# A change to a kernel

A Trainium2 kernel in raw Bass. Each change is traced through the code before it is run; then its result is given, and at the end why.

## The inputs

From the reference program:

~~~python
kernel_name = 'mk_hybrid_d1_jaxref_r8_f5af06'
~~~

The reference program's inputs, by name, type and shape:

~~~text
L0_attn_a_x: float32 [8, 512, 128]
L0_attn_a_norm_w: float32 [128]
L0_attn_a_Wq: float32 [128, 128]
L0_attn_a_Wk: float32 [128, 128]
L0_attn_a_Wv: float32 [128, 128]
L0_attn_a_Wqf: float32 [8, 16]
L0_attn_a_Wkf: float32 [8, 16]
L0_attn_a_Wout: float32 [256, 128]
L0_attn_b_xk: float32 [4, 128, 128]
L0_attn_b_xv: float32 [4, 128, 128]
L0_attn_b_time_decay: float32 [128, 1]
L0_attn_b_time_first: float32 [128, 1]
L0_attn_b_time_mix_k: float32 [1, 1, 128]
L0_attn_b_time_mix_v: float32 [1, 1, 128]
L0_attn_b_time_mix_r: float32 [1, 1, 128]
L0_attn_b_Wk: float32 [128, 128]
L0_attn_b_Wv: float32 [128, 128]
L0_attn_b_Wr: float32 [128, 128]
L0_attn_b_Wo: float32 [128, 128]
L0_ffn_router_w: float32 [128, 8]
L0_ffn_router_b: float32 [8]
L0_ffn_w1: float32 [8, 128, 1024]
L0_ffn_w2: float32 [8, 512, 128]
~~~

## The kernel

This version passes the check below. Parts that the changes do not touch are left out, as marked.

~~~python
import concourse.bass as bass
from concourse import mybir
from contextlib import ExitStack
F32 = mybir.dt.float32
BF16 = mybir.dt.bfloat16
I32 = mybir.dt.int32
U32 = mybir.dt.uint32
ALU = mybir.AluOpType
ACT = mybir.ActivationFunctionType
AX = mybir.AxisListType
P = 128
B = 8
T = 512
TPB = T // P
NT = B * TPB
H = 16
HD = P // H
FEAT = 16
WIN = 64
NW = T // WIN
NP = H // 2
PARTS = 3
# ... lines 23 to 28 stand in the diff
ROW = P + 1
SLOTS = NT + E - 1
EPS_LN = 1e-5
EPS_RMS = 1e-6
EPS_LIN = 1e-6
EPS_RWKV = 1e-8
K_CLAMP = 60.0
PRODUCTS = [(0, 0), (0, 1), (0, 2), (1, 0), (1, 1), (2, 0)]
class Chain:
    def __init__(self, engine, sem):
        self.engine, self.sem, self.base, self.n = engine, sem, 0, 0
    def at(self, base):
        self.base, self.n = base, 0
    def link(self, ins):
        self.n += 1
        ins.then_inc(self.sem, 1)
        self.engine.wait_ge(self.sem, self.base + self.n)
# ... lines 46 to 55 left out
def build(nc, x_in, norm_w, Wq, Wk, Wv, Wqf, Wkf, Wout, xk_in, xv_in, time_decay, time_first,
# ... lines 57 to 59 left out
    xn_dram = {name: nc.dram_tensor(f"{name}_xn_dram", (NT * P, ROW), F32).ap() for name in ("ffn1", "ffn2")}
    y_dram = nc.dram_tensor("y_dram", ((NT + SLOTS) * P, P), F32).ap()
    with ExitStack() as ctx:
        def sb(name, shape, dt=F32):
            return ctx.enter_context(nc.sbuf_tensor(name, shape, dt))
        X = sb("X", [P, NT, P])
        ident = sb("ident", [P, P])
        identb = sb("identb", [P, P], BF16)
        mv = sb("mv", [P, NT, 2])
        rstd = sb("rstd", [P, NT])
        stats = sb("stats", [P, NT, 6])
        half = sb("half", [P, NT])
        tokens = sb("tokens", [P, SLOTS, 2], U32)
        expert = sb("expert", [1, SLOTS], I32)
        pmax = sb("pmax", [P, NT])
        build_attention(nc, x_tiles, norm_w, Wq, Wk, Wv, Wqf, Wkf, Wout, X, ident, identb, mv, rstd, stats, half)
        w1s = sb("w1s", [P, E, 2, FFN])
        w2s = sb("w2s", [P, E, KF, P])
        xn = sb("xn", [P, NT, ROW])
        yg = sb("yg", [P, NT, P])
        first = (w1, w2, w1s, w2s)
        for name in ("ffn1", "ffn2"):
            build_route(nc, name, X, xn, ident, mv, rstd, stats, half, router_w, router_b, tokens, expert,
                        pmax, xn_dram[name], first)
            build_experts(nc, name, ident, w1s, w2s, expert, tokens, xn_dram[name], y_dram)
            if name == "ffn1":
                build_rwkv(nc, X, yg, y_dram, xn, ident, mv, rstd, stats, half, time_decay, time_first, mix_k, mix_v, mix_r,
                           Wk_b, Wv_b, Wr_b, Wo_b)
# ... lines 88 to 94 stand in the diff
    opening = [("feat", 0, 0, 0), ("kweight", 0, 0, 0), ("turn", 0, 0, 0), ("k2weight", 0, 0, 0), ("proj", 0, 0, 0),
               ("proj", 0, 1, 0), ("turn", 1, 0, 0), ("proj", 0, 2, 0), ("proj", 1, 0, 0), ("proj", 1, 1, 0),
               ("proj", 1, 2, 0), ("v", 0, 0, 0)]
    jobs = [(*job, k % 6) for k, job in enumerate(opening)]
    side = [4]
    def extra(kind, b, n):
        jobs.append((kind, b, n, 0, side[0]))
        side[0] = 9 - side[0]
    for b in range(B):
# ... lines 104 to 121 stand in the diff
                    extra("v", b + 1, 0)
            if n == 5 and behind:
                extra("back", b - 1, 0)
# ... lines 125 to 133 stand in the diff
    for kind, count in (("norm", 4), ("back", 2), ("out", 1)):
        for n in range(count):
            extra(kind, B - 1, n)
    return jobs
def build_attention(nc, x_tiles, norm_w, Wq, Wk, Wv, Wqf, Wkf, Wout, X, ident, identb, mv, rstd, stats, half):
    LIN = [[(0, 0)], [(1, 0)], [(2, 0), (3, 2 * P)]]
# ... lines 140 to 143 left out
    SUM = 16
    GROUPS = [(0, 4), (4, 8), (8, 16), (16, 24), (24, 32)]
    group_of = [next(g for g, (lo, hi) in enumerate(GROUPS) if b * TPB < hi) for b in range(B)]
    jobs = plan()
    parts_dram = nc.dram_tensor("parts_dram", (3, B, len(PRODUCTS), P, T), BF16).ap()
    negmax_dram = nc.dram_tensor("negmax_dram", (B, NP * NW, PARTS * P), BF16).ap()
    with ExitStack() as ctx:
        def sb(name, shape, dt=F32):
            return ctx.enter_context(nc.sbuf_tensor(name, shape, dt))
        def sem(name):
            return ctx.enter_context(nc.semaphore(name))
        def both(name):
            return [sem(name + "_even"), sem(name + "_odd")]
        sc = ctx.enter_context(nc.psum_tensor("scores", [P, 6, T], F32))
        acc = ctx.enter_context(nc.psum_tensor("acc", [P, 2, T], F32))
        qs = [sb(f"qs{u}", [P, NP, T], BF16) for u in range(2)]
        ks = [sb(f"ks{u}", [P, WIN + NP * T], BF16) for u in range(2)]
# ... lines 161 to 185 left out
        gain, shift = sb("gain", [P, NT]), sb("shift", [P, NT])
        x_in_s, w_in_s, wo_s = [sem(f"x_loaded{g}") for g in range(len(GROUPS))], sem("w_loaded"), sem("wout_loaded")
        const_s, pads_s, vpad_s, maskq_s = sem("consts"), sem("pads_ready"), both("vpad_zeroed"), sem("maskq_ready")
        pch, vch = sem("pool_steps"), sem("dve_steps")
        stat_s, scale_s, resid_s = sem("stats_done"), sem("scales_done"), sem("residual_ready")
        weights_s, feat_s, wkpT_s, wk2_s = sem("weights_ready_q"), sem("feat_done"), sem("wkpT_ready"), sem("wk2_ready")
        feat_ps, wkpT_ps, wk2_ps = sem("feat_psum"), sem("wkpT_psum"), sem("wk2_psum")
        hn_s, hnT_s, hT_s = sem("hn_ready"), sem("hnT_psum"), sem("hT_ready")
        proj_s, v_s = sem("proj_psum"), sem("v_psum")
        part1_s, rest_s, parts_s = sem("first_part"), sem("rest_ready"), sem("parts_ready")
        vready, vmoved = sem("v_spread"), sem("v_moved")
        stored, q_loaded, k_loaded, k2_loaded = (both(n) for n in ("parts_stored", "q_loaded", "k_loaded", "k2_loaded"))
        nm_stored, nm_loaded = both("negmax_stored"), both("negmax_loaded")
        masked_s = sem("lin_masked")
        mjob, tjob, ujob, njob, bjob, ojob = (sem(n) for n in (
            "max_scores", "negmax_transposed", "unit_scores", "sums_transposed", "y_transposed", "out_ready"))
        maxed, split_s, exped, normed, backed, added = (sem(n) for n in (
            "max_done", "negmax_split", "weights_ready", "normalised", "yT_ready", "out_added"))
        pv_s, copied = sem("unit_summed"), sem("sums_copied")
        pe_go, sp_go = sem("pe_goes"), sem("sp_goes")
# ... lines 206 to 212 left out
        def masks(b, n):
            return 2 * (b * NL + n) + 2
# ... lines 215 to 217 left out
        def _(sp):
            def load_x(g):
                lo, hi = GROUPS[g]
                sp.dma_start(X[:, lo:hi, :], x_tiles[:, lo:hi, :]).then_inc(x_in_s[g], 16)
            def store(b, n, part):
                u = b % 2
                for m, (kp, qp) in enumerate(PRODUCTS):
                    if (qp if n == 0 else kp) == part:
                        sp.dma_start(parts_dram[n, b, m], parts[:, u, n, part]).then_inc(stored[u], 16)
# ... lines 227 to 236 left out
                for part in range(1, PARTS):
                    store(b, 2, part)
            def load(b, n, dst, loaded):
                src = parts_dram[n, b].rearrange("m (d x h) t -> x (m d) (h t)", x=2, h=NP)
                for hh in range(2):
                    rows = slice(hh * HALF, hh * HALF + ROWS)
# ... lines 243 to 251 stand in the diff
                load(b, 2, lambda rows: k2s[u][rows, :, :].rearrange("r h t -> r (h t)"), k2_loaded)
            def negmax(b):
                u = b % 2
                sp.wait_ge(split_s, b + 1)
                sp.dma_start(negmax_dram[b], nm[:, u].rearrange("k c q -> k (c q)")).then_inc(nm_stored[u], 16)
                sp.wait_ge(nm_stored[u], 16 * (b // 2 + 1))
                rows = negmax_dram[b].rearrange("(h k) (c f q) -> h f c k q", h=2, f=2, q=WIN)
                for hh in range(2):
                    lo = HALF * hh + ROWS
                    for f in range(2):
                        sp.dma_start(qs[u][lo:lo + PARTS, :, :].rearrange("c m (w f q) -> c f (m w) q", f=2, q=WIN)[:, f],
# ... lines 263 to 269 left out
                sp.dma_start(wkfT[:], Wkf.rearrange("d f -> f d")).then_inc(w_in_s, 16)
            for g in range(1, len(GROUPS)):
                load_x(g)
            for y in range(2):
                for g in range(4):
                    lo = 64 * y + SUM * g
# ... lines 276 to 290 stand in the diff
                    store_all(b + 2)
                    sp.wait_ge(stored[b % 2], SPLIT * (b // 2 + 2))
# ... lines 293 to 299 stand in the diff
            def scales(g):
                part = slice(*GROUPS[g])
                pool.wait_ge(stat_s, g + 1)
                ch.link(nc.gpsimd.tensor_scalar(t1[:, part], mv[:, part, 1], EPS_LN, None, ALU.add))
                ch.link(nc.gpsimd.tensor_tensor(rstd[:, part], t1[:, part], half[:, part], ALU.pow))
                ch.link(nc.gpsimd.tensor_tensor(t1[:, part], rstd[:, part], rstd[:, part], ALU.mult))
                ch.link(nc.gpsimd.tensor_tensor(t1[:, part], t1[:, part], mv[:, part, 1], ALU.mult))
                ch.link(nc.gpsimd.tensor_scalar(t1[:, part], t1[:, part], EPS_RMS, None, ALU.add))
                ch.link(nc.gpsimd.tensor_tensor(r2[:, part], t1[:, part], half[:, part], ALU.pow))
                nc.gpsimd.tensor_tensor(hs[:, part], rstd[:, part], r2[:, part], ALU.mult).then_inc(scale_s, 1)
            nc.gpsimd.memset(half[:], -0.5)
            ch.link(nc.gpsimd.memset(same[:], 0.0))
            ch.link(nc.gpsimd.memset(ident[:], 0.0))
            nc.gpsimd.affine_select(out=ident[:], in_=ident[:], compare_op=ALU.not_equal, fill=1.0,
# ... lines 314 to 317 left out
            ch.link(nc.gpsimd.tensor_copy(identb[:], ident[:]))
            nc.gpsimd.memset(hT[:, :, 0:WIN], 0.0).then_inc(const_s, 1)
            scales(0)
            scales(1)
            scales(2)
            ch.link(nc.gpsimd.memset(maskq[:], 0.0))
            for lo in (0, WIN):
                m = maskq[lo:lo + WIN, :, :]
                ch.link(nc.gpsimd.affine_select(out=m, in_=m, compare_op=ALU.is_ge, fill=NEG, base=0,
                                                pattern=[[0, NW], [1, P]], channel_multiplier=-1))
                ch.link(nc.gpsimd.affine_select(out=m, in_=m, compare_op=ALU.is_ge, fill=NEG, base=WIN,
                                                pattern=[[0, NW], [-1, P]], channel_multiplier=1))
            nc.gpsimd.memset(maskq[:, 0, 0:WIN], NEG).then_inc(maskq_s, 1)
            ch.link(nc.gpsimd.memset(vpad[1][:], 0.0))
# ... lines 332 to 348 stand in the diff
                    pool.sem_inc(vmoved, 1)
                if kind == "unit" and n < NL:
                    pool.wait_ge(exped, scores_read(b, n, a))
                    for kc, col in LIN[n % len(LIN)]:
                        m = prob[:, n % RP, a, :].rearrange("p (h n) -> p h n", h=2)[:, :, col:col + P]
# ... lines 354 to 359 stand in the diff
                        r = nc.gpsimd.tensor_scalar(X[:, t, :], X[:, t, :], gain[:, t:t + 1], shift[:, t:t + 1],
                                                    ALU.mult, ALU.add)
                    r.then_inc(resid_s, 1)
        @block.scalar
        def _(act):
            for kind, b, n, a, slot in jobs:
                u = b % 2
                ps = sc[:, slot, :]
                if kind == "kweight":
                    act.wait_ge(wkpT_ps, 1)
                    nc.scalar.activation(wkpT[:], ps[:, 0:P], ACT.Copy).then_inc(wkpT_s, 1)
                if kind == "k2weight":
                    act.wait_ge(wk2_ps, 1)
                    nc.scalar.activation(wk2[:], ps[:, 0:P], ACT.Copy).then_inc(wk2_s, 1)
                if kind == "turn":
# ... lines 375 to 377 left out
                    nc.scalar.activation(hT[:, u, WIN:], ps[:, 0:T], ACT.Copy).then_inc(hT_s, 1)
                if kind == "proj":
                    act.wait_ge(proj_s, 3 * b + n + 1)
                    if b >= 2 and n == 0:
                        act.wait_ge(stored[u], SPLIT * (b // 2))
                    nc.scalar.activation(parts[:, u, n, 0, :], ps, ACT.Copy).then_inc(part1_s, 1)
                if kind == "v":
                    act.wait_ge(v_s, b + 1)
                    act.wait_ge(vpad_s[u], 2)
                    if b >= 2:
                        act.wait_ge(pv_s, (b - 1) * NU)
                    for s in range(2):
                        nc.scalar.activation(values(u, 1, s), ps[:, 0:T].rearrange("p (t h s d) -> p s t h d", t=TPB, s=2, d=HD)[:, s],
                                             ACT.Copy).then_inc(vready, 1)
                if kind == "back":
                    act.wait_ge(bjob, 2 * b + n + 1)
                    nc.scalar.activation(yT[:, n, :], ps, ACT.Copy).then_inc(backed, 1)
# ... lines 395 to 407 left out
        def _(dve):
            V = nc.vector
            ch = Chain(dve, vch)
            def statistics(g):
                lo, hi = GROUPS[g]
# ... lines 413 to 416 left out
                for t in range(lo, hi):
                    last = V.bn_aggr(mv[:, t, :], stats[:, t, :])
                last.then_inc(stat_s, 1)
            def tokens_in(b):
# ... lines 421 to 423 left out
                for t in range(TPB):
                    k = b * TPB + t
                    h = V.tensor_scalar(hn[:, b % 2, t, :], X[:, k, :], mv[:, k, 0:1], hs[:, k:k + 1], ALU.subtract,
                                        ALU.mult)
                h.then_inc(hn_s, 1)
            def copy_sums(b, c):
                last = (NL // 2 - 1, NL - 1, NL + 1, NU - 1)[c]
                dve.wait_ge(pv_s, unit_no(b, last) + 1)
                V.tensor_copy(sums_sb[:, c // 2, c % 2, :], acc[:, c % 2, :]).then_inc(copied, 1)
            copy_at = {}
# ... lines 434 to 440 stand in the diff
                V.tensor_scalar(dst[:].rearrange("p (d h) -> p h d", h=H), w[:].rearrange("p (h d) -> p h d", d=HD),
                                nw[:], None, ALU.mult)
            V.tensor_scalar(wv[:], wv[:], nw[:], None, ALU.mult)
            V.tensor_copy(qrep[:], wqfT[:].unsqueeze(2).broadcast_to([FEAT, HD, H]))
            V.tensor_copy(krep[:], wkfT[:].unsqueeze(2).broadcast_to([FEAT, HD, H])).then_inc(weights_s, 1)
            statistics(1)
            for kind, b, n, a, slot in jobs:
                u = b % 2
                ps = sc[:, slot, :]
                if kind == "feat":
                    dve.wait_ge(const_s, 1)
                    dve.wait_ge(feat_ps, 1)
                    V.tensor_tensor(feat[:].rearrange("p (d h) -> p d h", h=H), ps[:, 0:P].rearrange("p (d h) -> p d h", h=H),
                                    same[:].unsqueeze(1).broadcast_to([P, HD, H]), ALU.mult).then_inc(feat_s, 1)
# ... lines 455 to 457 left out
                if kind == "proj":
                    dve.wait_ge(part1_s, 3 * b + n + 1)
                    ch.link(V.tensor_tensor(rem[:, n], ps, parts[:, u, n, 0, :], ALU.subtract))
                    V.sem_inc(rest_s, 1)
                    ch.link(V.tensor_copy(parts[:, u, n, 1, :], rem[:, n]))
# ... lines 463 to 475 stand in the diff
                if kind == "negmax":
                    dve.wait_ge(tjob, b + 1)
                    tr = ps[0:NP * NW, 0:P]
                    ch.link(V.tensor_copy(nm[:, u, 0, :], tr))
                    ch.link(V.tensor_tensor(nr[:], tr, nm[:, u, 0, :], ALU.subtract))
                    ch.link(V.tensor_copy(nm[:, u, 1, :], nr[:]))
                    V.tensor_tensor(nm[:, u, 2, :], nr[:], nm[:, u, 1, :], ALU.subtract).then_inc(split_s, 1)
                if kind == "norm":
# ... lines 484 to 486 left out
                    ch.link(V.tensor_scalar(den[:, g], s[:, :, HD], EPS_LIN if n < 2 else 0.0, None, ALU.add))
                    ch.link(V.reciprocal(rden[:, g], den[:, g]))
                    V.tensor_tensor(ytok[:, n // 2, half_t * g:half_t * g + half_t].rearrange("p t (h d) -> p (t h) d", d=HD),
                                    s[:, :, 0:HD], rden[:, g].unsqueeze(2).broadcast_to([P, half_t * H, HD]),
                                    ALU.mult).then_inc(normed, 1)
                if kind == "out":
# ... lines 493 to 495 left out
                    V.tensor_tensor(x, ps[:, 0:T], x, ALU.add).then_inc(added, 1)
# ... lines 497 to 509 left out
        def _(pe):
            free = [None] * 6
            def take(bank, banks, reader, value):
                for used in {free[k] for k in range(bank, bank + banks)} - {None}:
                    pe.wait_ge(*used)
                    pe.sem_inc(pe_go, 1)
# ... lines 516 to 518 left out
            def lin_scores(u, j, part, a, slot):
                p = j + 4 * a
                for kc, col in LIN[part]:
                    for hh in range(2):
                        rows = slice(HALF * hh, HALF * hh + ROWS)
                        mm = nc.tensor.matmul(sc[:, slot + hh, col:col + T - P * kc], k2s[u][rows, p, P * kc:P * kc + P],
                                              qs[u][rows, p, P * kc:], start=True, stop=True)
                return mm
            def win_scores(u, j, a, slot):
# ... lines 528 to 533 left out
                for w in range(NW):
                    for hh in range(2):
                        rows = slice(HALF * hh, HALF * hh + ROWS + PARTS)
                        mm = nc.tensor.matmul(sc[:, slot + hh, WIN * w:WIN * w + WIN], ks[u][rows, T * p + WIN * w:T * p + WIN * w + P],
# ... lines 538 to 540 left out
            def max_scores(u, m, slot):
# ... lines 542 to 546 left out
                for wq in range(NW // 2):
                    for hh, f in tiles:
                        rows = slice(HALF * hh, HALF * hh + ROWS)
                        w = 2 * wq + f
                        mm = nc.tensor.matmul(sc[half_of(f), slot + hh, P * wq:P * wq + P],
# ... lines 552 to 555 left out
            def sums(u, n):
# ... lines 557 to 563 left out
                for x, (w, col, width, at) in enumerate(todo):
                    for a in range(2):
                        for hh in range(2):
                            g = a + 2 * hh
                            mm = nc.tensor.matmul(acc[32 * g:32 * g + 32, j // 2, col:col + width],
# ... lines 569 to 571 left out
            def unit_sums(b, n):
# ... lines 573 to 575 left out
                if n in opens and 4 * b + opens.index(n) >= 2:
                    pe.wait_ge(copied, 4 * b + opens.index(n) - 1)
                if n == NL:
                    pe.wait_ge(vmoved, b + 1)
                if n < NL:
                    pe.wait_ge(masked_s, masks(b, n))
# ... lines 582 to 584 left out
            for kind, b, n, a, slot in jobs:
# ... lines 586 to 591 left out
                if kind == "kweight":
                    take(slot, 1, wkpT_s, 1)
                    pe.wait_ge(const_s, 1)
                    nc.tensor.transpose(sc[:, slot, 0:P], wkp[:], ident[:]).then_inc(wkpT_ps, 1)
# ... lines 596 to 600 left out
                if kind == "turn":
                    take(slot, 1, hT_s, b + 1)
                    pe.wait_ge(hn_s, b + 1)
                    for t in range(TPB):
                        tr = nc.tensor.transpose(sc[:, slot, P * t:P * t + P], hn[:, u, t, :], ident[:])
                    tr.then_inc(hnT_s, 1)
# ... lines 607 to 613 left out
                if kind == "v":
                    take(slot, 1, vready, 2 * b + 2)
                    for t in range(TPB):
                        mm = nc.tensor.matmul(sc[:, slot, P * t:P * t + P], hT[:, u, WIN + P * t:WIN + P * t + P], wv[:],
# ... lines 618 to 655 left out
                if kind == "norm":
                    take(slot, 1, normed, 4 * b + n + 1)
                    pe.wait_ge(copied, 4 * b + 2 * (n // 2) + 2)
                    for k in range(TPB // 2):
                        t = TPB // 2 * (n % 2) + k
                        for y in range(2):
                            tr = nc.tensor.transpose(sc[:, slot, P * (2 * k + y):P * (2 * k + y) + P],
                                                     sums_sb[:, n // 2, y, P * t:P * t + P], ident[:])
                    tr.then_inc(njob, 1)
                if kind == "back":
                    take(slot, 1, backed, 2 * b + n + 1)
                    pe.wait_ge(normed, 4 * b + 2 * n + 2)
                    for t in range(TPB):
                        tr = nc.tensor.transpose(sc[:, slot, P * t:P * t + P], ytok[:, n, t, :], ident[:])
                    tr.then_inc(bjob, 1)
                if kind == "out":
# ... lines 672 to 676 left out
                    for t in range(TPB):
                        for k in range(2):
                            mm = nc.tensor.matmul(sc[:, slot, P * t:P * t + P], yT[:, k, P * t:P * t + P], wo[:, k, :],
                                                  start=k == 0, stop=k == 1)
                    mm.then_inc(ojob, 1)
def normalise_tokens(nc, dve, ch, X, xn, stats, mv, rstd, stat_s, scale_s, xn_s, ready=None):
# ... lines 683 to 699 left out
def build_route(nc, name, X, xn, ident, mv, rstd, stats, half, router_w, router_b, tokens, expert,
                pmax, xn_dram, weights):
    with ExitStack() as ctx:
        def sb(n, shape, dt=F32):
            return ctx.enter_context(nc.sbuf_tensor(f"{name}_{n}", shape, dt))
        def sem(n):
            return ctx.enter_context(nc.semaphore(f"{name}_{n}"))
        trp = ctx.enter_context(nc.psum_tensor(f"{name}_trp", [P, 2, T], F32))
        logit_ps = ctx.enter_context(nc.psum_tensor(f"{name}_logit_ps", [P, NT, E], F32))
        cnt_ps = ctx.enter_context(nc.psum_tensor(f"{name}_cnt_ps", [P, 2, 512], F32))
        token_ps = ctx.enter_context(nc.psum_tensor(f"{name}_token_ps", [P, 3, SLOTS], F32))
        xT = sb("xT", [P, 2, T])
# ... lines 712 to 717 left out
        before, oneb = sb("before", [P, P], BF16), sb("oneb", [P, P], BF16)
# ... lines 719 to 721 left out
        steps = sb("steps", [P, NT])
# ... lines 723 to 733 left out
        r_in, w_in, stat_s, scale_s, xn_s, tr_s, xT_s, logit_s = (sem(n) for n in (
# ... lines 735 to 738 left out
        const_s, pch, vch, shift_s, exp_s, hot_s, cnt_s = (sem(n) for n in (
# ... lines 740 to 742 left out
        def _(sp):
            sp.dma_start(rw[:], router_w).then_inc(r_in, 16)
            sp.dma_start(rb[:], router_b.partition_broadcast(P)).then_inc(r_in, 16)
            if weights:
                w1, w2, w1s, w2s = weights
# ... lines 748 to 754 left out
            if weights:
                sp.wait_ge(w_in, 32 * E)
# ... lines 757 to 778 left out
        def _(act):
            for b in range(B):
                act.wait_ge(tr_s, b + 1)
                if b >= 2:
                    act.wait_ge(logit_s, b - 1)
                nc.scalar.activation(xT[:, b % 2, :], trp[:, b % 2, :], ACT.Copy).then_inc(xT_s, 1)
# ... lines 785 to 788 left out
            nc.scalar.activation(intile[:, :, 1, :], intile[:, :, 2, :], ACT.Copy, scale=part[:]).then_inc(lane_s, 1)
        @block.tensor
        def _(pe):
            pe.wait_ge(r_in, 32)
            for b in range(B + 1):
                if b < B:
                    pe.wait_ge(xn_s, b + 1)
                    if b >= 2:
                        pe.wait_ge(xT_s, b - 1)
                    for t in range(TPB):
                        tr = nc.tensor.transpose(trp[:, b % 2, P * t:P * t + P], xn[:, TPB * b + t, 0:P], ident[:])
                    tr.then_inc(tr_s, 1)
                if b:
                    pe.wait_ge(xT_s, b)
                    for t in range(TPB):
                        mm = nc.tensor.matmul(logit_ps[:, TPB * (b - 1) + t, :], xT[:, (b - 1) % 2, P * t:P * t + P],
                                              rw[:], start=True, stop=True)
                    mm.then_inc(logit_s, 1)
# ... lines 807 to 809 left out
            nc.tensor.matmul(cnt_ps[:, 0, 0:E * NT], before[:], h, start=True, stop=True).then_inc(cnt_s, 1)
            nc.tensor.matmul(cnt_ps[:, 1, 0:E * NT], oneb[:], h, start=True, stop=True).then_inc(cnt_s, 1)
            pe.wait_ge(tile_s, 2)
            pe.wait_ge(lane_s, 1)
            for t in range(NT):
                if t % TPB == 0:
                    pe.wait_ge(tile_s, 3 + t // TPB)
                mm = nc.tensor.matmul(token_ps[:].rearrange("p a s -> p (a s)"), atlane[:, t, :],
                                      intile[:, t, :, :].rearrange("p a s -> p (a s)"), start=t == 0, stop=t == NT - 1)
            mm.then_inc(token_s, 1)
        @block.vector
        def _(dve):
# ... lines 822 to 864 left out
            V.tensor_tensor(intile[:, :, 2, :], reached[:, :, 0:SLOTS], reached[:, :, 1:], ALU.subtract).then_inc(tile_s, 1)
            dve.wait_ge(tile_s, 1)
            V.tensor_tensor(intile[:, :, 0, :], intile[:, :, 2, :], tileno[:].unsqueeze(2).broadcast_to([P, NT, SLOTS]),
                            ALU.mult).then_inc(tile_s, 1)
            ch.link(V.tensor_reduce(lane[:], reached[:], AX.X, ALU.add))
            ch.link(V.scalar_tensor_tensor(lane[:], lane[:], -float(P), slotf[:], ALU.mult, ALU.add))
            for t in range(NT):
                at = V.tensor_scalar(atlane[:, t, :], lanes[:], lane[:, t:t + 1], None, ALU.is_equal)
                if t % TPB == TPB - 1:
                    at.then_inc(tile_s, 1)
            dve.wait_ge(pch, 2)
            ch.link(V.tensor_tensor(ended[:], slotno[:].unsqueeze(2).broadcast_to([1, SLOTS, E]),
                                    end[0:1, :].unsqueeze(1).broadcast_to([1, SLOTS, E]), ALU.is_ge))
            ch.link(V.tensor_reduce(past[:], ended[:], AX.X, ALU.add))
            ch.link(V.tensor_scalar(past[:], past[:], float(E - 1), None, ALU.min))
            ch.link(V.tensor_copy(expert[:], past[:]))
            dve.wait_ge(token_s, 1)
            ch.link(V.tensor_copy(found[:], token_ps[:]))
            ch.link(V.scalar_tensor_tensor(token[:], found[:, 0, :], float(P), found[:, 1, :], ALU.mult, ALU.add))
            V.tensor_copy(tokens[:, :, 0], token[:])
            ch.link(V.scalar_tensor_tensor(back[:], found[:, 2, :], -1.0, spare[:], ALU.add, ALU.mult))
            V.tensor_tensor(tokens[:, :, 1], token[:], back[:], ALU.subtract)
# ... lines 887 to 893 stand in the diff
        sems = []
        def sem(n):
            sems.append(nc.alloc_semaphore(f"{name}_{n}"))
            return sems[-1]
        ctx.callback(nc.all_engine_barrier)
        ctx.callback(nc.clear_and_free_semaphores, sems)
        up = ctx.enter_context(nc.psum_tensor(f"{name}_up", [P, 2, 2, FFN], F32))
        hid_ps = ctx.enter_context(nc.psum_tensor(f"{name}_hid_ps", [P, KF, P], F32))
# ... lines 902 to 1039 stand in the diff
        got = [ctx.enter_context(nc.semaphore(f"{name}_gathered{q}")) for q in range(NT // Q)]
        add_s, out_s = (ctx.enter_context(nc.semaphore(f"{name}_{n}")) for n in ("added", "out_stored"))
        block = ctx.enter_context(nc.Block())
        @block.sync
        def _(sp):
            for q in range(NT // Q):
                sp.dma_start(yg[:, Q * q:Q * q + Q, :],
                             y_dram[Q * P * q:Q * P * (q + 1), :].rearrange("(t p) d -> p t d", p=P)).then_inc(got[q], 16)
            for q in range(NT // Q):
                sp.wait_ge(add_s, q + 1)
                sp.dma_start(out_tiles[:, Q * q:Q * q + Q, :], X[:, Q * q:Q * q + Q, :]).then_inc(out_s, 16)
            sp.wait_ge(out_s, 16 * (NT // Q))
        @block.vector
        def _(dve):
            for q in range(NT // Q):
                dve.wait_ge(got[q], 16)
                x = X[:, Q * q:Q * q + Q, :]
                nc.vector.tensor_tensor(x, x, yg[:, Q * q:Q * q + Q, :], ALU.add).then_inc(add_s, 1)
def build_rwkv(nc, X, yg, y_dram, xn, ident, mv, rstd, stats, half, time_decay, time_first, mix_k, mix_v, mix_r,
# ... lines 1059 to 1067 left out
    with ExitStack() as ctx:
        def sb(n, shape, dt=F32):
            return ctx.enter_context(nc.sbuf_tensor(f"rwkv_{n}", shape, dt))
        sems = []
        def sem(n):
            sems.append(nc.alloc_semaphore(f"rwkv_{n}"))
            return sems[-1]
        ctx.callback(nc.all_engine_barrier)
        ctx.callback(nc.clear_and_free_semaphores, sems)
        ps = ctx.enter_context(nc.psum_tensor("rwkv_ps", [P, 2, 3, T], F32))
        ops = ctx.enter_context(nc.psum_tensor("rwkv_out", [P, 2, T], F32))
# ... lines 1079 to 1085 left out
        xT = sb("xT", [P, B, 1 + T])
# ... lines 1087 to 1090 left out
        w_in, tr_s, w_s, stat_s, scale_s, xn_s, xtr_s, xT_s = (sem(n) for n in (
            "loaded", "w_transposed", "w_ready", "stats_done", "scales_done", "xn_ready", "x_transposed",
            "xT_ready"))
        got = [sem(f"gathered{q}") for q in range(LN)]
        k_s, v_s, r_s, kmin_s, kc_s, er_s, er1_s, kv_s, fkc_s, fkv_s, sk_s, sv_s, num_s, dr_s, rd_s, o_s, out_s, add_s, x_s = (
            sem(n) for n in ("k_psum", "v_psum", "r_psum", "k_clamped", "k_exp", "r_exp", "r_exp_plus_one", "kv_ready",
                             "first_k", "first_kv", "k_scanned", "kv_scanned", "numerator", "denominator", "reciprocal", "o_ready", "out_psum", "added",
                             "experts_added"))
        pch, vch, ach, lam_s = (sem(n) for n in ("pool_steps", "dve_steps", "act_steps", "lam_ready"))
        pool_go = sem("pool_goes")
        block = ctx.enter_context(nc.Block())
        @block.sync
        def _(sp):
            for q in range(LN):
                sp.dma_start(yg[:, LNT * q:LNT * q + LNT, :],
                             y_dram[LNT * P * q:LNT * P * (q + 1), :].rearrange("(t p) d -> p t d", p=P)).then_inc(got[q], 16)
# ... lines 1107 to 1113 left out
        def _(pool):
            ch = Chain(pool, pch)
            for q in range(LN + 1):
                if q < LN:
                    pool.wait_ge(got[q], 16)
                    x = X[:, LNT * q:LNT * q + LNT, :]
                    nc.gpsimd.tensor_tensor(x, x, yg[:, LNT * q:LNT * q + LNT, :], ALU.add).then_inc(x_s, 1)
# ... lines 1121 to 1124 left out
            def output(b, u):
                pool.wait_ge(rd_s, b + 1)
                pool.sem_inc(pool_go, 1)
                nc.gpsimd.tensor_tensor(o[:, u, :], num[:, u, :], rd[:, u, :], ALU.mult).then_inc(o_s, 1)
            def body(b, k, u, first, last):
# ... lines 1130 to 1134 left out
                pool.sem_inc(pool_go, 1)
                ch.link(nc.gpsimd.tensor_tensor(dn[:, u, :], fkc[:, u, :], sk[:, u, 0:T], ALU.add))
                pool.sem_inc(pool_go, 1)
# ... lines 1138 to 1141 left out
                pool.sem_inc(pool_go, 1)
                nc.gpsimd.tensor_tensor(dr[:, u, :], dn[:, u, :], er1[:, u, :], ALU.mult).then_inc(dr_s, 1)
# ... lines 1144 to 1147 left out
                pool.sem_inc(pool_go, 1)
                nc.gpsimd.tensor_tensor(num[:, u, :], fkv[:, u, :], sv[:, u, 0:T], ALU.add).then_inc(num_s, 1)
# ... lines 1150 to 1155 left out
        def _(act):
# ... lines 1157 to 1161 left out
            for b in range(B):
                act.wait_ge(xtr_s, b + 1)
                nc.scalar.activation(xT[:, b, 1:], ops[:, b % 2, :], ACT.Copy).then_inc(xT_s, 1)
            act.wait_ge(lam_s, 2)
            def body(b, k, u, first, last):
# ... lines 1167 to 1173 left out
                nc.scalar.activation(fkc[:, u, :], kc[:, u, :], ACT.Copy, scale=etf[:]).then_inc(fkc_s, 1)
# ... lines 1175 to 1184 left out
        def _(pe):
            pe.wait_ge(w_in, 16 * 9)
            for k in range(4):
                tr = nc.tensor.transpose(ps[:, 0, 0, P * k:P * k + P], wraw[:, k, :], ident[:])
            tr.then_inc(tr_s, 1)
            for b in range(B):
# ... lines 1191 to 1193 left out
                for t in range(TPB):
                    tr = nc.tensor.transpose(ops[:, b % 2, P * t:P * t + P], xn[:, TPB * b + t, 0:P], ident[:])
# ... lines 1196 to 1202 left out
            def body(b, k, u, first, last):
# ... lines 1204 to 1210 left out
                for t in range(TPB):
                    mm = nc.tensor.matmul(ops[:, u, P * t:P * t + P], o[:, u, P * t:P * t + P], wT[:, 3, :],
# ... lines 1213 to 1270 left out
def kernel(**inputs):
# ... lines 1272 to 1277 left out
    for name in _INS:
        a = _np.ascontiguousarray(inputs[name])
        arrays[f"in_{name}_dram"] = a
        args.append(nc.dram_tensor(f"in_{name}_dram", a.shape, _mybir.dt.from_np(a.dtype), kind="ExternalInput").ap())
# ... lines 1282 to 1285 left out
~~~

## The check

Each version is built for the chip and then run in the instruction-level simulator with its race detector on. The run must end, and the outputs must be finite and agree with the reference within bounds. A version can fail by a data race, a semaphore race, a deadlock, NaN or inf, wrong values, a read of memory that it has not written, or a refusal by the build. The simulator fills memory that was never written with NaN and refuses most reads of bytes that still belong to an earlier tile.

## Change 1, to the kernel above

~~~diff
--- before.py
+++ after.py
@@ -23,6 +23,7 @@
 ROWS = 6 * HD
 HALF = 64
 NEG = -1.0e30
+SLOTSC = 3
 E = 8
 FFN = 512
 KF = FFN // P
@@ -88,7 +89,7 @@
             else:
                 build_combine(nc, name, X, yg, y_dram, out_tiles)
             first = None
-LOADED = 16 * 2
+LOADED = 16 * 4
 SPLIT = 16 * 18
 def plan():
     LIN_UNITS, UNITS = 12, 16
@@ -104,18 +105,18 @@
         behind, after, ahead = b > 0, b + 1 < B, b + 2 < B
         for n in range(UNITS):
             jobs += [("unit", b, n, 0, 0), ("unit", b, n, 1, 2)]
-            if n == 0:
-                if behind:
-                    extra("negmax", b, 0)
-                if ahead:
-                    extra("turn", b + 2, 0)
+            late = 0 if behind else 1
+            if n == 0 and behind:
+                extra("negmax", b, 0)
+            if n == late and ahead:
+                extra("turn", b + 2, 0)
             if n in (1, 3) and behind:
                 for half in range(2):
                     extra("norm", b - 1, n - 1 + half)
-            if n == 2 and ahead:
+            if n == 2 + late and ahead:
                 extra("proj", b + 2, 0)
                 extra("proj", b + 2, 1)
-            if n == 4:
+            if n == 4 + late:
                 if ahead:
                     extra("proj", b + 2, 2)
                 if after:
@@ -125,9 +126,9 @@
                 extra("back", b - 1, 1)
             if n == 7 and behind:
                 extra("out", b - 1, 0)
-            if b == 0 and 4 <= n < 8:
-                jobs += [("max", 0, 2 * n - 8, 0, 4), ("max", 0, 2 * n - 7, 0, 4)]
-            if b == 0 and n == 8:
+            if b == 0 and 2 <= n < 10:
+                jobs.append(("max", 0, n - 2, 0, 4))
+            if b == 0 and n == 10:
                 extra("negmax", 0, 0)
             if n >= 8 and after:
                 jobs.append(("max", b + 1, n - 8, 0, 4))
@@ -243,9 +244,11 @@
                     sp.dma_start(dst(rows), src[hh]).then_inc(loaded[b % 2], 16)
                     if b >= 2:
                         sp.wait_ge(loaded[b % 2], LOADED * (b // 2) + 16 * hh + 16)
-            def load_qk(b):
+            def load_q(b):
                 u = b % 2
                 load(b, 0, lambda rows: qs[u][rows, :, :].rearrange("r h t -> r (h t)"), q_loaded)
+            def load_k(b):
+                u = b % 2
                 load(b, 1, lambda rows: ks[u][rows, WIN:], k_loaded)
             def load_k2(b):
                 u = b % 2
@@ -276,15 +279,20 @@
                     sp.dma_start(wo[lo:lo + SUM, :, :], Wout.rearrange("(k g y r) n -> g y r k n", k=2, g=4, y=2)[g, y])\
                         .then_inc(wo_s, 16)
             store_all(0)
-            sp.wait_ge(pads_s, 1)
             sp.wait_ge(stored[0], SPLIT)
             load_k2(0)
-            load_qk(0)
+            load_q(0)
+            sp.wait_ge(k2_loaded[0], LOADED)
+            sp.wait_ge(q_loaded[0], LOADED)
+            sp.wait_ge(pads_s, 1)
+            load_k(0)
             sp.wait_ge(k_loaded[0], LOADED)
             store_all(1)
             sp.wait_ge(stored[1], SPLIT)
             load_k2(1)
-            load_qk(1)
+            load_q(1)
+            sp.wait_ge(pads_s, 2)
+            load_k(1)
             for b in range(B):
                 negmax(b)
                 if b + 2 < B:
@@ -293,7 +301,8 @@
                     sp.wait_ge(exped, scores_read(b, NL - 1, 1))
                     load_k2(b + 2)
                     sp.wait_ge(exped, scores_read(b, NU - 1, 1))
-                    load_qk(b + 2)
+                    load_q(b + 2)
+                    load_k(b + 2)
         @block.gpsimd
         def _(pool):
             ch = Chain(pool, pch)
@@ -332,17 +341,14 @@
             for s in range(2):
                 nc.gpsimd.memset(vpad[1][:].rearrange("p w (h s) r -> p (w h) s r", s=2)
                                  [:, :, s, SUM * s + HD:SUM * s + HD + 1], 1.0).then_inc(vpad_s[1], 1)
-            for g in range(3, len(GROUPS)):
-                scales(g)
-            ch.link(nc.gpsimd.tensor_scalar(shift[:], mv[:, :, 0], -1.0, None, ALU.mult))
-            ch.link(nc.gpsimd.tensor_tensor(shift[:], shift[:], rstd[:], ALU.mult))
-            ch.link(nc.gpsimd.tensor_scalar(gain[:], rstd[:], 1.0, None, ALU.add))
             for kind, b, n, a, slot in jobs:
                 if kind == "v":
                     u = b % 2
                     pool.wait_ge(vready, 2 * b + 2)
                     if b:
                         pool.wait_ge(masked_s, masks(b - 1, 4))
+                    else:
+                        pool.wait_ge(vpad_s[1], 2)
                     for s in range(2):
                         ch.link(nc.gpsimd.tensor_copy(values(u, 0, s)[WIN:], values(u, 1, s)[0:WIN]))
                         ch.link(nc.gpsimd.tensor_copy(values(u, 0, s)[0:WIN, 1:], values(u, 1, s)[WIN:, 0:TPB - 1]))
@@ -354,6 +360,12 @@
                         sel = nc.gpsimd.affine_select(out=m, in_=m, compare_op=ALU.is_ge, fill=0.0, base=0,
                                                       pattern=[[0, 2], [1, P]], channel_multiplier=-1)
                     sel.then_inc(masked_s, 1)
+                if (kind, b, a) == ("unit", 0, 1) and n in (4, 7):
+                    scales(3 if n == 4 else 4)
+                if (kind, b, n, a) == ("unit", 0, 9, 1):
+                    ch.link(nc.gpsimd.tensor_scalar(shift[:], mv[:, :, 0], -1.0, None, ALU.mult))
+                    ch.link(nc.gpsimd.tensor_tensor(shift[:], shift[:], rstd[:], ALU.mult))
+                    ch.link(nc.gpsimd.tensor_scalar(gain[:], rstd[:], 1.0, None, ALU.add))
                 if (kind, n, a) == ("unit", NL, 0):
                     pool.wait_ge(hn_s, b + 1)
                     for t in range(b * TPB, b * TPB + TPB):
@@ -434,7 +446,7 @@
             for b in range(B):
                 for c, last in enumerate((NL // 2 - 1, NL - 1, NL + 1, NU - 1)):
                     copy_at[unit_no(b, last) + LAG] = (b, c)
-            V.memset(ks[0][:], 1.0)
+            V.memset(ks[0][:], 1.0).then_inc(pads_s, 1)
             statistics(0)
             dve.wait_ge(w_in_s, 96)
             for dst, w in ((wqp, wq), (wkp, wk)):
@@ -463,13 +475,13 @@
                     V.tensor_tensor(parts[:, u, n, 2, :], rem[:, n], parts[:, u, n, 1, :], ALU.subtract)\
                         .then_inc(parts_s, 1)
                 if (kind, b, n) == ("proj", 0, 2):
-                    V.memset(ks[1][:], 1.0).then_inc(pads_s, 1)
                     statistics(2)
                     ch.link(V.memset(vpad[0][:], 0.0))
                     for s in range(2):
                         V.memset(vpad[0][:].rearrange("p w (h s) r -> p (w h) s r", s=2)
                                  [:, :, s, SUM * s + HD:SUM * s + HD + 1], 1.0).then_inc(vpad_s[0], 1)
                 if (kind, b, n) == ("proj", 1, 2):
+                    V.memset(ks[1][:], 1.0).then_inc(pads_s, 1)
                     tokens_in(2)
                     statistics(3)
                     statistics(4)
@@ -887,7 +899,7 @@
 def build_experts(nc, name, ident, w1s, w2s, expert, tokens, xn_dram, y_dram):
     R = 8
     Q = 4
-    AHEAD = 4
+    AHEAD = 5
     with ExitStack() as ctx:
         def sb(n, shape, dt=F32):
             return ctx.enter_context(nc.sbuf_tensor(f"{name}_{n}", shape, dt))
@@ -902,138 +914,112 @@
         xT_ps = ctx.enter_context(nc.psum_tensor(f"{name}_xT_ps", [P, 512], F32))
         y_ps = ctx.enter_context(nc.psum_tensor(f"{name}_y_ps", [P, 2, 512], F32))
         xt, xT = sb("xt", [P, R, ROW]), sb("xTs", [P, R, P])
-        index = sb("index", [P, R, 2], U32)
         sa, hg, hgT, yo = sb("sa", [P, Q, FFN]), sb("hg", [P, Q, FFN]), sb("hgT", [P, Q, KF, P]), sb("yo", [P, R, P])
         loaded = [sem(f"tile_loaded{u}") for u in range(R)]
         stored = [sem(f"tile_stored{u}") for u in range(R)]
-        tr_s, xT_s, a_s, g_s, silu_s, hg_s, hgtr_s, hgT_s, y_s, yo_s, pch, pe_go, pool_go = (sem(n) for n in (
+        tr_s, xT_s, a_s, g_s, silu_s, hg_s, hgtr_s, hgT_s, y_s, yo_s, pe_go, pool_go = (sem(n) for n in (
             "x_transposed", "xT_ready", "a_psum", "g_psum", "silu_done", "hidden_ready", "hidden_transposed",
-            "hiddenT_ready", "y_psum", "y_ready", "pool_steps", "pe_goes", "pool_goes"))
+            "hiddenT_ready", "y_psum", "y_ready", "pe_goes", "pool_goes"))
         block = ctx.enter_context(nc.Block())
-        def steps(engine, step):
-            for i in (0, 1):
-                for u in range(R):
-                    step(i, u)
-            with engine.Fori(2, (SLOTS + 1) // R - 1) as i:
-                for u in range(R):
-                    step(i, u)
-            for u in range(R):
-                step((SLOTS + 1) // R - 1, u)
-            step((SLOTS + 1) // R, 0)
-        def has(s, lo, hi=SLOTS):
-            return not isinstance(s, int) or lo <= s < hi
+        def uses(s):
+            return 16 * (s // R + 1)
         @block.gpsimd
         def _(pool):
-            ch = Chain(pool, pch)
-            def load(s, u):
-                ch.link(nc.gpsimd.tensor_copy(index[:, u:u + 1, :], tokens[:, bass.ds(s, 1), :]))
+            def load(s):
+                nc.gpsimd.indirect_dma_start(
+                    out=xt[:, s % R, :], out_offset=None, in_=xn_dram,
+                    in_offset=bass.IndirectOffsetOnAxis(ap=tokens[:, s, 0:1], axis=0)).then_inc(loaded[s % R], 16)
+            for s in range(AHEAD):
+                load(s)
+            for s in range(SLOTS):
+                if s + AHEAD < SLOTS:
+                    load(s + AHEAD)
+                pool.wait_ge(yo_s, s + 1)
                 pool.sem_inc(pool_go, 1)
                 nc.gpsimd.indirect_dma_start(
-                    out=xt[:, u, :], out_offset=None, in_=xn_dram,
-                    in_offset=bass.IndirectOffsetOnAxis(ap=index[:, u, 0:1], axis=0)).then_inc(loaded[u], 16)
-            def step(i, u):
-                s, a = i * R + u, (u + AHEAD) % R
-                if has(s + AHEAD, 0):
-                    if has(s + AHEAD, R):
-                        pool.wait_ge(stored[a], (i + (u + AHEAD) // R) * 16)
-                        pool.sem_inc(pool_go, 1)
-                    ch.at(s + AHEAD)
-                    load(s + AHEAD, a)
-                if has(s, 0):
-                    pool.wait_ge(yo_s, s + 1)
-                    pool.sem_inc(pool_go, 1)
-                    nc.gpsimd.indirect_dma_start(
-                        out=y_dram, out_offset=bass.IndirectOffsetOnAxis(ap=index[:, u, 1:2], axis=0),
-                        in_=yo[:, u, :], in_offset=None).then_inc(stored[u], 16)
-            for s in range(AHEAD):
-                load(s, s)
-            steps(pool, step)
-            for u in range(R):
-                pool.wait_ge(stored[u], 16 * ((SLOTS - 1 - u) // R + 1))
+                    out=y_dram, out_offset=bass.IndirectOffsetOnAxis(ap=tokens[:, s, 1:2], axis=0),
+                    in_=yo[:, s % R, :], in_offset=None).then_inc(stored[s % R], 16)
+            for s in range(SLOTS - R, SLOTS):
+                pool.wait_ge(stored[s % R], uses(s))
         @block.scalar
         def _(act):
-            def step(i, u):
-                s, v = i * R + u, (u - 1) % Q
-                if has(s, 0):
+            for s in range(SLOTS + 1):
+                if s < SLOTS:
                     act.wait_ge(a_s, s + 1)
-                    if has(s, Q):
+                    if s >= Q:
                         act.wait_ge(hg_s, s - Q + 1)
-                    nc.scalar.activation(sa[:, u % Q, :], up[:, u % 2, 0, :], ACT.Silu).then_inc(silu_s, 1)
-                if has(s, 1, SLOTS + 1):
+                    nc.scalar.activation(sa[:, s % Q, :], up[:, s % 2, 0, :], ACT.Silu).then_inc(silu_s, 1)
+                if s >= 1:
                     act.wait_ge(hgtr_s, s)
-                    if has(s, Q + 1, SLOTS + 1):
+                    if s > Q:
                         act.wait_ge(y_s, s - Q)
-                    nc.scalar.activation(hgT[:, v], hid_ps[:], ACT.Copy).then_inc(hgT_s, 1)
-            steps(act, step)
+                    nc.scalar.activation(hgT[:, (s - 1) % Q], hid_ps[:], ACT.Copy).then_inc(hgT_s, 1)
         @block.vector
         def _(dve):
-            def step(i, u):
-                s, v, n = i * R + u, (u - 2) % R, (u + 1) % R
-                if has(s, 0):
+            dve.wait_ge(tr_s, 1)
+            nc.vector.tensor_copy(xT[:, 0, :], xT_ps[:, 0:P]).then_inc(xT_s, 1)
+            for s in range(SLOTS + 2):
+                if s < SLOTS:
                     dve.wait_ge(g_s, s + 1)
                     dve.wait_ge(silu_s, s + 1)
-                    if has(s, Q):
+                    if s >= Q:
                         dve.wait_ge(hgtr_s, s - Q + 1)
-                    nc.vector.tensor_tensor(hg[:, u % Q, :], up[:, u % 2, 1, :], sa[:, u % Q, :], ALU.mult).then_inc(hg_s, 1)
-                if has(s, 0, SLOTS - 1):
+                    nc.vector.tensor_tensor(hg[:, s % Q, :], up[:, s % 2, 1, :], sa[:, s % Q, :], ALU.mult).then_inc(hg_s, 1)
+                if s + 1 < SLOTS:
                     dve.wait_ge(tr_s, s + 2)
-                    if has(s, R - 1, SLOTS - 1):
-                        dve.wait_ge(g_s, s - R + 2)
-                    nc.vector.tensor_copy(xT[:, n, :], xT_ps[:, 0:P]).then_inc(xT_s, 1)
-                if has(s, 2, SLOTS + 2):
-                    dve.wait_ge(y_s, s - 1)
-                    if has(s, R + 2, SLOTS + 2):
-                        dve.wait_ge(stored[v], (i - 1) * 16 if u < 2 else i * 16)
-                    nc.vector.tensor_scalar(yo[:, v, :], y_ps[:, v % 2, 0:P], xt[:, v, P:P + 1], None, ALU.mult)\
+                    nc.vector.tensor_copy(xT[:, (s + 1) % R, :], xT_ps[:, 0:P]).then_inc(xT_s, 1)
+                if s >= 2:
+                    v = s - 2
+                    dve.wait_ge(y_s, v + 1)
+                    if v >= R:
+                        dve.wait_ge(stored[v % R], uses(v - R))
+                    nc.vector.tensor_scalar(yo[:, v % R, :], y_ps[:, v % 2, 0:P], xt[:, v % R, P:P + 1], None, ALU.mult)\
                         .then_inc(yo_s, 1)
-            dve.wait_ge(tr_s, 1)
-            nc.vector.tensor_copy(xT[:, 0, :], xT_ps[:, 0:P]).then_inc(xT_s, 1)
-            steps(dve, step)
         @block.tensor
         def _(pe):
-            def transpose_x(u):
-                return nc.tensor.transpose(xT_ps[:, 0:P], xt[:, u, 0:P], ident[:])
-            def slices(w, u, lo):
-                e = pe.snap(number[u], min_val=0, max_val=E - 1)
+            number = [pe.alloc_register(f"{name}_expert{u}") for u in range(R)]
+            def transpose_x(s):
+                return nc.tensor.transpose(xT_ps[:, 0:P], xt[:, s % R, 0:P], ident[:])
+            def slices(w, s, lo):
+                e = pe.snap(number[s % R], min_val=0, max_val=E - 1)
                 return [w[:, bass.ds(e, 1)].rearrange("p a k n -> p (a k) n")[:, k, :] for k in lo]
-            number = [pe.alloc_register(f"{name}_expert{u}") for u in range(R)]
-            def step(i, u):
-                s, d, n = i * R + u, (u - 2) % R, (u + 1) % R
-                if has(s, 0):
-                    pe.reg_load(number[u], expert[0:1, bass.ds(s, 1)])
-                    wa, wg = slices(w1s, u, (0, 1))
+            pe.reg_load(number[0], expert[0:1, 0:1])
+            pe.wait_ge(loaded[0], 16)
+            transpose_x(0).then_inc(tr_s, 1)
+            for s in range(SLOTS + 2):
+                if s < SLOTS:
+                    wa, wg = slices(w1s, s, (0, 1))
                     pe.wait_ge(xT_s, s + 1)
-                    if has(s, 2):
+                    if s >= 2:
                         pe.wait_ge(hg_s, s - 1)
                         pe.sem_inc(pe_go, 1)
-                    nc.tensor.matmul(up[:, u % 2, 0, :], xT[:, u, :], wa, start=True, stop=True).then_inc(a_s, 1)
-                if has(s, 1, SLOTS + 1):
+                    nc.tensor.matmul(up[:, s % 2, 0, :], xT[:, s % R, :], wa, start=True, stop=True).then_inc(a_s, 1)
+                if 1 <= s <= SLOTS:
                     pe.wait_ge(hg_s, s)
-                    if has(s, 2, SLOTS + 1):
+                    if s >= 2:
                         pe.wait_ge(hgT_s, s - 1)
                     pe.sem_inc(pe_go, 1)
                     for k in range(KF):
-                        tr = nc.tensor.transpose(hid_ps[:, k, :], hg[:, (u - 1) % Q, P * k:P * k + P], ident[:])
+                        tr = nc.tensor.transpose(hid_ps[:, k, :], hg[:, (s - 1) % Q, P * k:P * k + P], ident[:])
                     tr.then_inc(hgtr_s, 1)
-                if has(s, 0):
-                    nc.tensor.matmul(up[:, u % 2, 1, :], xT[:, u, :], wg, start=True, stop=True).then_inc(g_s, 1)
-                if has(s, 0, SLOTS - 1):
-                    pe.wait_ge(loaded[n], (i + (u == R - 1)) * 16 + 16)
+                if s < SLOTS:
+                    nc.tensor.matmul(up[:, s % 2, 1, :], xT[:, s % R, :], wg, start=True, stop=True).then_inc(g_s, 1)
+                if s + 1 < SLOTS:
+                    pe.reg_load(number[(s + 1) % R], expert[0:1, s + 1:s + 2])
+                    pe.wait_ge(loaded[(s + 1) % R], uses(s + 1))
                     pe.wait_ge(xT_s, s + 1)
                     pe.sem_inc(pe_go, 1)
-                    transpose_x(n).then_inc(tr_s, 1)
-                if has(s, 2, SLOTS + 2):
-                    wd = slices(w2s, d, range(KF))
+                    transpose_x(s + 1).then_inc(tr_s, 1)
+                if s >= 2:
+                    wd = slices(w2s, s - 2, range(KF))
                     pe.wait_ge(hgT_s, s - 1)
-                    if has(s, 4, SLOTS + 2):
+                    if s >= 4:
                         pe.wait_ge(yo_s, s - 3)
                     pe.sem_inc(pe_go, 1)
                     for k in range(KF):
-                        mm = nc.tensor.matmul(y_ps[:, d % 2, 0:P], hgT[:, d % Q, k, :], wd[k], start=k == 0, stop=k == KF - 1)
+                        mm = nc.tensor.matmul(y_ps[:, s % 2, 0:P], hgT[:, (s - 2) % Q, k, :], wd[k], start=k == 0,
+                                              stop=k == KF - 1)
                     mm.then_inc(y_s, 1)
-            pe.wait_ge(loaded[0], 16)
-            transpose_x(0).then_inc(tr_s, 1)
-            steps(pe, step)
 def build_combine(nc, name, X, yg, y_dram, out_tiles):
     Q = 8
     with ExitStack() as ctx:
~~~

### Trace

1. Hunks in order.
 - Constants: adds `SLOTSC = 3`.
 - `LOADED` goes from `16 * 2` to `16 * 4`.
 - `plan()`: moves turn/proj/v jobs by `late` for batch 0, spreads the eight `max` jobs of batch 0 over units 2 to 9, and moves its `negmax` to unit 10. This touches `sc` banks 4 and 5.
 - `load_qk` splits into `load_q` and `load_k`.
 - SP start: new waits on `k2_loaded[0]`, `q_loaded[0]` and `pads_s`. The SP loop calls both halves.
 - Pool: `scales(3)`, `scales(4)`, `shift` and `gain` move into the job loop, and the first `v` gets a `vpad_s[1]` wait.
 - DVE: the `ks[0]` memset now increments `pads_s`, and the `ks[1]` memset moves to after `("proj", 1, 2)`.
 - Experts: `AHEAD` 5, `index` and `pch` removed, the device loop becomes a Python loop over `SLOTS` = 32 + 8 - 1 = 39.

2. `SLOTSC` is read by no printed line, so it alters nothing visible.

3. `LOADED`: does its new value agree with what a load adds? The writer is `load`:
 `for hh in range(2):` then `rows = slice(hh * HALF, hh * HALF + ROWS)` then `sp.dma_start(dst(rows), src[hh]).then_inc(loaded[b % 2], 16)`.
 The printed lines run up to `rows`, and the hunk goes on with the `dma_start`, so no line of the loop body is hidden. hh = 0 adds 16 and hh = 1 adds 16, so one call adds 32. The Trainium skill's DMA page says all sixteen units of a DMA's increment arrive together with the landed data as a total of 16, whatever the split over engines. A DMA with increment 16 therefore cannot give 32. The old constant 32 agrees with two DMAs; the new 64 does not.

4. First trip of SP. `store_all(0)`, then `sp.wait_ge(stored[0], SPLIT)` with SPLIT = 288. Three values of n with six products each give 18 stores, 18 * 16 = 288, if `store_all` covers them. Its middle is left out, but this diff does not change it. The wait passes once the DVE parts are ready. `load_k2(0)` puts `k2_loaded[0]` at 32, and `load_q(0)` puts `q_loaded[0]` at 32. Next comes `sp.wait_ge(k2_loaded[0], LOADED)`, which asks for 64.
 Can anything else raise `k2_loaded[0]`? It is passed only to `load(b, 2, ..., k2_loaded)`, and index 0 belongs to even b. The next even call is `load_k2(2)`, inside `for b in range(B)` on this same SP stream, behind this wait. `load_k2(1)` raises index 1 and is also behind it. No other printed line increments it. SP stops here with 32 against 64.

5. Do the other uses absorb the factor? For b = 2, `sp.wait_ge(loaded[b % 2], LOADED * (b // 2) + 16 * hh + 16)` with hh = 0 asks for 64 + 16 = 80. The true count after that DMA would be 32 + 16 = 48. With the old constant it asked for 48 exactly. So the multiplier is meant as the amount per earlier batch, and the new value is wrong in that place as well. `sp.wait_ge(k_loaded[0], LOADED)` would likewise ask for 64 against 32.

6. What do the other engines do meanwhile? SP never reaches `store_all(1)`, `load_k(0)` or `negmax(0)`. Unit scores for batch 0 need `ks[0]`, which `load_k(0)` fills, and `nm_loaded`, which `negmax` raises. The PE waits for these are in left-out lines, but SP's own wait already cannot end, and the block cannot finish without SP.

7. Could a race be reported before SP stops? Pads: `V.memset(ks[0][:], 1.0).then_inc(pads_s, 1)` precedes everything on DVE, and `sp.wait_ge(pads_s, 1)` guards `load_k(0)`. The later `ks[1]` memset takes `pads_s` to 2, and `sp.wait_ge(pads_s, 2)` stands before `load_k(1)`. Both increments come from DVE in order, so neither wait is ambiguous. `load_q(0)` writes `qs[0]`, which the `ks` memset does not touch. Moving the pads wait after it exposes nothing.

8. Pool: `scales(3)` now follows unit 4 of batch 0. It waits `stat_s` for 4, given by `statistics(3)` after `("proj", 1, 2)`, which stands in the opening jobs. `scales(4)` follows unit 7, where `stat_s` needs 5, from the same place. `shift` reads `rstd`, whose producing op is linked by `ch.link`. The first residual of batch 0 comes at unit 12 (`NL` by the unit count), after `gain` at unit 9. Nothing here fires earlier than step 4. The first `v` waits `vpad_s[1]` for 2, which Pool's own earlier memsets supply.

9. Plan: batch 0 gives `max` n - 2 for n = 2 to 9, so eight jobs 0 to 7, then `negmax` at 10. That is the same number as before. They use slots 4 and 5, whose reuse `take` guards. `turn` at 1, the first projections at 3 and the last at 5 keep their order.

10. Experts: is `load(s + 5)` safe without a wait on `stored`? It overwrites the `xt` of tile s - 3. At trip s = 3 it writes slot 0, whose last reader is DVE's scaling of tile 0. Pool's trip 2 has already passed `pool.wait_ge(yo_s, 3)`, above the 1 needed. At s = 20, tile 25 overwrites tile 17 with `yo_s` at 20 against 18. At s = 33, tile 38 overwrites tile 30 with 33 against 31. `yo` reuse is held by `dve.wait_ge(stored[v % R], uses(v - R))`, for v = 8: 16. The final waits cover 31 to 38, with `uses(38)` = 80 for slot 6, which matches its five stores (6, 14, 22, 30, 38). Index operands now come straight from `tokens`, which stays unwritten during this block. This part closes.

11. Weighing: the rewritten experts and the moved Pool work hold on the printed lines. The doubled `LOADED` makes SP wait for 64 on a semaphore that can hold only 32, on every schedule, in the opening of attention and long before the other changed blocks. The forecast is that the run stalls there and ends as a deadlock. The only doubt is an unseen second increment of `k2_loaded`, which the fully printed loop makes very unlikely.

Verdict before the run: it deadlocks (chance of passing: 2 in 100).

### Result

The version deadlocked.

~~~text
DeadlockException: Deadlock detected!
simulate(): machine quiescent with 28 timeline(s) still parked — deadlock:
  core 0 I-102: parked on SemWait { wait: SyncWait { sync_type: semaphore, id: 140, ant_name: Some("k2_loaded_even"), wait_mode: sem_ge_imm, wait_value: Some(64), wait_reg: None }, receive_overhead_ns: 0 }
  core 0 I-1176: parked on SemWait { wait: SyncWait { sync_type: semaphore, id: 149, ant_name: Some("unit_scores"), wait_mode: sem_ge_imm, wait_value: Some(1), wait_reg: None }, receive_overhead_ns: 8 }
  core 0 I-2205: parked on SemWait { wait: SyncWait { sync_type: semaphore, id: 147, ant_name: Some("max_scores"), wait_mode: sem_ge_imm, wait_value: Some(1), wait_reg: None }, receive_overhead_ns: 7 }
[cut]
~~~

## Trying a fix

Step 4 found this fault: I-102 is SP parked on k2_loaded_even for 64, where the two DMAs of load_k2(0) give 32. The unit_scores and max_scores waits likely starve behind it. LOADED = 16 * 4 is at fault; restoring 16 * 2 also mends step 5's sums.

~~~diff
--- before.py
+++ after.py
@@ -90,5 +90,5 @@
                 build_combine(nc, name, X, yg, y_dram, out_tiles)
             first = None
-LOADED = 16 * 4
+LOADED = 16 * 2
 SPLIT = 16 * 18
 def plan():
~~~

Two DMAs per load give 32, so the opening waits and the per-batch sums 32 * (b // 2) + 16 * hh + 16 can all be met. A second fault may show: plan() now puts max(1, 0) before max(0, 7). If the left-out waits on max_scores count by batch and n, that order likely deadlocks, which keeps confidence moderate. Chance of passing: 42 in 100.

The patched version failed with a data race.

~~~text
RaceCondition: Serialization hazard (Pool instruction with Q7 core 4 writing SBUF partitions 64-79 then Pool instruction with Q7 core 0 writing SBUF partitions 64-79): the earlier instruction is Pool instruction #76 and engine Pool is only synchronized with Pool instructions through #71 when the current instruction issues; two Q7 cores both reading, or both writing, the same 16 SBUF partitions at the same time can corrupt data and hang the Pool engine (seen on trn2 hardware). Make the Pool engine wait for the earlier instruction's completion before it issues the current one.
Earlier instruction:
[cut]
~~~

### A second try, on top of the first

The first fault is gone and a second shows; the message is cut before its instructions. With late = 1, ("v", 1) follows unit (0, 5), but Pool still waits for masks(0, 4). The last link of scales(3) fits #71; hs is #72, and unit 5's four affine_selects are #73 to #76. Core 4 of #76 serves partitions 64-79, as does core 0 of the tensor_copy starting at WIN. Waiting for masks(0, 5), 12, orders it and keeps the move. The same shift has a likely second slip: max(1, 0) precedes max(0, 7), so left-out counts such as NP * b + n + 1 would block DVE at nine max_scores after eight. Max jobs 0 to 7 in units 1 to 8, then negmax, restore the order while keeping one per unit.

~~~diff
--- before.py
+++ after.py
@@ -127,7 +127,7 @@
             if n == 7 and behind:
                 extra("out", b - 1, 0)
-            if b == 0 and 2 <= n < 10:
-                jobs.append(("max", 0, n - 2, 0, 4))
-            if b == 0 and n == 10:
+            if b == 0 and 1 <= n < 9:
+                jobs.append(("max", 0, n - 1, 0, 4))
+            if b == 0 and n == 8:
                 extra("negmax", 0, 0)
             if n >= 8 and after:
@@ -347,5 +347,5 @@
                     pool.wait_ge(vready, 2 * b + 2)
                     if b:
-                        pool.wait_ge(masked_s, masks(b - 1, 4))
+                        pool.wait_ge(masked_s, masks(b - 1, 5 if b == 1 else 4))
                     else:
                         pool.wait_ge(vpad_s[1], 2)
~~~

Count 12 comes from selects earlier in Pool's own order, so the wait can end and covers hs and #76 before the copies. Later batches keep v after unit 4. Batch 0 now finishes its maxima and negmax before max(1, 0), as the passing kernel did. The bank reuse stays under take. Remaining risk lies in the left-out waits and the unrolled experts, which no run has reached yet. Chance of passing: 73 in 100.

The patched version passed the check.

The pass confirms the patched version as a whole; it was not run on a chip. The Pool wait cures the race: its count covers exactly the selects issued before the copies, and the copies give up running beside unit 5's selects. The max move rests on a guess at left-out counts, and no run tested it alone. It keeps one job per unit, but it starts batch 0's maxima at unit 1 instead of unit 2 and puts batch 0's `negmax` back at unit 8. `SLOTSC` remains unused.

## Why change 1 failed

`LOADED`, used as a target or per-round multiplier, must equal what one `load` call adds. The rule comes from the code: two DMAs of 16 each, which the old constant matched. On a chip no increment could lift 32 to 64, so the run would hang.

The second rule is one of order on Pool. A later Pool instruction whose start partition gives the same 16 partitions to another Q7 core, both instructions reading them or both writing them, needs a wait or an explicit drain that covers the earlier one. The Trainium skill's GPSIMD page says that consecutive Pool instructions are no barrier between the cores, and the message says that the hazard was seen on trn2 hardware.

Before the change, the `v` job of batch 1 came after unit 4 of batch 0 and before unit 5, so `masks(b - 1, 4)` covered the last select issued. Moving the job by `late` without moving the count took that protection away.

The trace in hindsight. Steps 3 and 4 decided the first stop. Step 3 misreports the DMA page: the sixteen units do not "arrive together". They may come singly, and the full total alone shows that all the data landed. The sum of 32 stands.

Step 6 is too broad in "Unit scores for batch 0 need `ks[0]`": `lin_scores` reads `k2s` and `qs`, and `ks` is read by the matmul of `win_scores`. SP's stop stands without that claim.

Steps 8 and 9 missed the second fault. Step 8 checks the first `v` and not the second, which now follows unit 5. Step 9 counts the moved jobs but passes over `v`, and over `max(1, 0)`, which change 1 puts between `max(0, 6)` and `max(0, 7)`. No run shows whether that interleaving fails: the first patched version had it and stopped at the race. Step 11 is false where it says that the moved Pool work holds on the printed lines, since those lines show that the wait before the moved copies does not cover unit 5's selects.

Step 10 recounts right, and the patched version passed with those expert lines unchanged.

To carry over. When a constant is a semaphore target, recount the increments one call really adds and check that any further one is not issued behind the wait itself. When a job moves, recount every wait whose number was fixed by its old place.
